# A change to a kernel

A Trainium2 kernel in raw Bass. Each change is traced through the code before it is run; then its result is given, and at the end why.

## The inputs

The reference program's inputs, by name, type and shape:

~~~text
L0_attn_x: float32 [2, 1024, 128]
L0_attn_Wq: float32 [128, 128]
L0_attn_Wk: float32 [8, 128]
L0_attn_Wv: float32 [8, 128]
L0_ffn_router_w: float32 [8, 128]
L0_ffn_router_b: float32 [8]
L0_ffn_gate_w: float32 [8, 128, 256]
L0_ffn_up_w: float32 [8, 128, 256]
L0_ffn_down_w: float32 [8, 256, 128]
L1_attn_Wq: float32 [256, 128]
L1_attn_Wk: float32 [256, 128]
L1_attn_Wv: float32 [1024, 128]
L1_attn_Wo: float32 [128, 1024]
L1_attn_g_weight: float32 [64]
L1_ffn_w_gate: int32 [384, 128]
L1_ffn_w_up: int32 [384, 128]
L1_ffn_w_down: int32 [128, 384]
~~~

## The kernel

This version passes the check below. Parts that the changes do not touch are left out, as marked.

~~~python
from contextlib import ExitStack
import numpy as np
import concourse.bass as bass
from concourse import mybir
F32, F32R, BF16, I32 = mybir.dt.float32, mybir.dt.float32r, mybir.dt.bfloat16, mybir.dt.int32
ALU = mybir.AluOpType
ACT = mybir.ActivationFunctionType
AX = mybir.AxisListType
P = 128
BATCH, SEQ = 2, 1024
TOKENS = BATCH * SEQ
TILES = TOKENS // P
CH = 512
CHUNKS = TOKENS // CH
TPC = CH // P
KT = SEQ // P
# ... lines 17 to 21 left out
HG = 4
GROUPS = H0 // HG
UNITS = CHUNKS * GROUPS
HEAD_TILES = 2
ROWS, SLOTS = P // HEAD_TILES, HG // HEAD_TILES
# ... lines 27 to 31 left out
MROW = DH0 * len(PRODUCTS0)
MARKS = 3
KROWS = MROW + MARKS
EXPERTS, DFF0 = 8, 256
# ... lines 36 to 39 left out
DISPATCH_TILES = KT
# ... lines 41 to 50 left out
class Norm:
    def __init__(self, nc, ctx, tag, buf):
        self.nc, self.b = nc, buf
        sem = lambda n: ctx.enter_context(nc.semaphore(f"{tag}_{n}"))
        self.stats, self.moments, self.logv, self.rstd = sem("stats"), sem("moments"), sem("logv"), sem("rstd")
        self.normed, self.turned, self.done, self.low = sem("normed"), sem("turned"), sem("xnT"), sem("low")
# ... lines 57 to 85 left out
    def scalar_rstd(self, act, c):
# ... lines 87 to 89 left out
        nc.scalar.activation(b["logv"][:, s], b["mv"][:, s, 1], ACT.Ln, bias=b["eps"][:, 0:1]).then_inc(self.logv, 1)
# ... lines 91 to 93 left out
    def scalar_rstd_several(self, act, c, n):
# ... lines 95 to 97 left out
        nc.scalar.activation(b["logv"][:, s], b["mv"][:, s, 1], ACT.Ln, bias=b["eps"][:, 0:1]).then_inc(self.logv, n)
# ... lines 99 to 101 left out
    def vector_rstd(self, dve, c, chained):
# ... lines 103 to 105 left out
        value, guess, square = (b["root"][:, n, :] for n in range(3))
# ... lines 107 to 117 left out
        nc.vector.scalar_tensor_tensor(out=b["rstd"][:, s], in0=square, scalar=1.5, in1=guess,
                                       op0=ALU.add, op1=ALU.mult).then_inc(self.rstd, 1)
    def vector_copy(self, dve, c, banks):
        dve.wait_ge(self.turned, c + 1)
        self.nc.vector.tensor_copy(self.b["xnT"][:, CH * c:CH * (c + 1)], banks[c % 2][:, :]).then_inc(self.done, 1)
    def tensor(self, pe, c, banks):
        nc, b = self.nc, self.b
        if c >= 2:
            pe.wait_ge(self.done, c - 1)
        for k in range(TPC):
            t = TPC * c + k
            pe.wait_ge(self.normed, t + 1)
            mm = nc.tensor.transpose(banks[c % 2][:, P * k:P * (k + 1)], self.row(t), b["ident"][:])
        mm.then_inc(self.turned, 1)
    def scalar_copy(self, act, c, banks):
        act.wait_ge(self.turned, c + 1)
        self.nc.scalar.activation(self.b["xnT"][:, CH * c:CH * (c + 1)], banks[c % 2][:, :],
                                  ACT.Copy).then_inc(self.done, 1)
    def scalar_high(self, act, c, bank, parts):
        act.wait_ge(self.turned, c + 1)
        self.nc.scalar.activation(parts[:, 0, CH * c:CH * (c + 1)], bank[:, :], ACT.Copy).then_inc(self.done, 1)
    def vector_low(self, dve, c, bank, parts):
        cols = slice(CH * c, CH * (c + 1))
        dve.wait_ge(self.done, c + 1)
        self.nc.vector.tensor_tensor(parts[:, 1, cols], bank[:, :], parts[:, 0, cols].bitcast(F32),
                                     ALU.subtract).then_inc(self.low, 1)
class Router:
    PARTS = (range(0, CHUNKS // 2), range(CHUNKS // 2, CHUNKS))
    LOGITS, SPOTS, COUNTS = 0, P, 2 * P
    def __init__(self, nc, sem, sb, xnT, norm, gates, spot):
        self.nc, self.xnT, self.norm = nc, xnT, norm
        self.gates, self.spot = gates, spot
        self.weights, self.bias = sb("rw_sb", [P, EXPERTS]), sb("rb_sb", [P, EXPERTS])
        self.rank = sb("rank", [P, EXPERTS])
        self.small = {n: sb(f"router_{n}", [P, TILES, EXPERTS]) for n in ("logit", "prob", "rest", "mark")}
        self.narrow = {n: sb(f"router_{n}", [P, TILES]) for n in ("max", "sum", "inv", "p1", "p2", "first")}
        self.sel = sb("router_sel", [P, 2, TILES, EXPERTS])
        self.chosen = sb("router_chosen", [P, DISPATCH_TILES, EXPERTS], BF16)
        self.picked = sb("router_picked", [P, 2, DISPATCH_TILES, EXPERTS])
        self.slot = sb("router_slot", [P, DISPATCH_TILES, EXPERTS])
        self.over, self.ahead = sb("router_over", [P, EXPERTS, DISPATCH_TILES]), sb("router_ahead", [P, EXPERTS, EXPERTS])
        self.tiles_of, self.start = sb("router_tiles", [P, EXPERTS]), sb("router_start", [P, EXPERTS])
        self.begun = sb("router_begun", [P, SLOT_TILES, EXPERTS - 1])
        self.owner, self.count = sb("router_owner", [P, 2, SLOT_TILES + 1], I32), sb("router_count", [P, SLOT_TILES])
        self.row = sb("router_row", [P, 2, DISPATCH_TILES])
# ... lines 163 to 168 stand in the diff
            sem(f"s_r_{n}") for n in ("chosen", "counts", "spot", "owner"))
        self.steps = 0
    def part_tiles(self, part):
        return slice(TPC * self.PARTS[part][0], TPC * (self.PARTS[part][-1] + 1))
    def gpsimd_constants(self, pool, tri, ident):
        nc = self.nc
        for e in range(EXPERTS):
            nc.gpsimd.memset(self.rank[:, e:e + 1], float(EXPERTS - e)).then_inc(self.s_rank, 1)
        nc.gpsimd.memset(self.ahead_rows[:, :, :], 0.0).then_inc(self.s_rank, 1)
        pool.wait_ge(self.s_rank, EXPERTS + 1)
        for e in range(1, EXPERTS):
            nc.gpsimd.memset(self.ahead_rows[:, e, 0:e], float(P)).then_inc(self.s_rank, 1)
        nc.gpsimd.iota(self.rows[:, :], [[P, SLOT_TILES]], base=0, channel_multiplier=0,
                       allow_small_or_imprecise_dtypes=True).then_inc(self.s_rank, 1)
        nc.gpsimd.memset(self.every[:, :], 1.0).then_inc(self.s_rank, 1)
        nc.gpsimd.tensor_tensor(self.before[:, :], tri[:, :], ident[:, :], ALU.subtract).then_inc(self.s_rank, 1)
        pool.wait_ge(self.s_rank, 2 * EXPERTS + 3)
    def tensor(self, pe, part, c, bank):
        pe.wait_ge(self.s_loaded, 32)
        pe.wait_ge(self.norm.done, c + 1)
        for t in range(TPC * c, TPC * (c + 1)):
            at = EXPERTS * (t - self.part_tiles(part).start)
            mm = self.nc.tensor.matmul(bank[:, at:at + EXPERTS], self.xnT[:, P * t:P * (t + 1)], self.weights[:],
                                       start=True, stop=True)
        mm.then_inc(self.s_logit, 1)
    def tensor_counts(self, pe, part, bank):
        pe.wait_ge(self.s_rank, 2 * EXPERTS + 3)
        pe.wait_ge(self.s_chosen, part + 1)
        count = DISPATCH_TILES * EXPERTS
        flat = self.chosen[:, :, :].rearrange("p t e -> p (t e)")
        self.nc.tensor.matmul(bank[:, self.SPOTS:self.SPOTS + count], self.before[:], flat, start=True, stop=False)
        for j in range(1, DISPATCH_TILES):
            self.nc.tensor.matmul(bank[:, self.SPOTS + EXPERTS * j:self.SPOTS + count], self.every[:],
                                  flat[:, 0:count - EXPERTS * j], start=False, stop=(j == DISPATCH_TILES - 1))
        for t in range(DISPATCH_TILES):
            mm = self.nc.tensor.matmul(bank[:, self.COUNTS:self.COUNTS + EXPERTS], self.every[:], self.chosen[:, t, :],
                                       start=(t == 0), stop=(t == DISPATCH_TILES - 1))
        mm.then_inc(self.s_counts, 1)
    def scalar_exp(self, act, part):
        s = self.part_tiles(part)
        act.wait_ge(self.s_shift, part + 1)
        self.nc.scalar.activation(self.small["prob"][:, s, :], self.small["logit"][:, s, :], ACT.Exp).then_inc(self.s_prob, 1)
    def chained(self, dve, instruction):
        self.steps += 1
        instruction.then_inc(self.s_route, 1)
        dve.wait_ge(self.s_route, self.steps)
    def views(self, part):
        s = self.part_tiles(part)
        count = s.stop - s.start
        wide = lambda name: self.narrow[name][:, s].unsqueeze(2).to_broadcast([P, count, EXPERTS])
        per_tile = lambda tile: tile[:].unsqueeze(1).to_broadcast([P, count, EXPERTS])
# ... lines 220 to 233 stand in the diff
        self.chained(dve, v.tensor_reduce(narrow["first"], small["mark"], axis=AX.X, op=ALU.max))
        self.chained(dve, v.tensor_tensor(small["sel1"], small["mark"], wide("first"), ALU.is_equal))
    def vector_second(self, dve, part):
        v = self.nc.vector
        small, narrow, wide, per_tile = self.views(part)
        self.chained(dve, v.scalar_tensor_tensor(out=small["rest"], in0=small["sel1"], scalar=BELOW, in1=small["logit"],
                                                 op0=ALU.mult, op1=ALU.add))
        self.chained(dve, v.tensor_reduce(narrow["p2"], small["rest"], axis=AX.X, op=ALU.max))
        self.chained(dve, v.tensor_tensor(small["mark"], small["rest"], wide("p2"), ALU.is_equal))
        self.chained(dve, v.tensor_tensor(small["mark"], small["mark"], per_tile(self.rank), ALU.mult))
        self.chained(dve, v.tensor_reduce(narrow["first"], small["mark"], axis=AX.X, op=ALU.max))
        self.chained(dve, v.tensor_tensor(small["sel2"], small["mark"], wide("first"), ALU.is_equal))
        v.tensor_tensor(self.chosen[:, :, :], small["sel1"], small["sel2"], ALU.add).then_inc(self.s_chosen, 1)
    def vector_shift(self, dve, part):
        v = self.nc.vector
        small, narrow, wide, per_tile = self.views(part)
        v.tensor_tensor(small["logit"], small["logit"], wide("max"), ALU.subtract).then_inc(self.s_shift, 1)
    def vector_gates(self, dve, part):
        v = self.nc.vector
        small, narrow, wide, per_tile = self.views(part)
        s = self.part_tiles(part)
        dve.wait_ge(self.s_prob, part + 1)
        self.chained(dve, v.tensor_reduce(narrow["sum"], small["prob"], axis=AX.X, op=ALU.add))
        self.chained(dve, v.reciprocal(narrow["inv"], narrow["sum"]))
        self.chained(dve, v.tensor_tensor(small["prob"], small["prob"], wide("inv"), ALU.mult))
        for j, name in enumerate(("p1", "p2")):
            self.chained(dve, v.tensor_tensor(small["mark"], self.sel[:, j, s, :], small["prob"], ALU.mult))
            self.chained(dve, v.tensor_reduce(narrow[name], small["mark"], axis=AX.X, op=ALU.add))
        self.chained(dve, v.tensor_tensor(narrow["sum"], narrow["p1"], narrow["p2"], ALU.add))
        self.chained(dve, v.reciprocal(narrow["inv"], narrow["sum"]))
        self.chained(dve, v.tensor_tensor(self.gates[:, 0, s], narrow["p1"], narrow["inv"], ALU.mult))
        self.chained(dve, v.tensor_tensor(self.gates[:, 1, s], narrow["p2"], narrow["inv"], ALU.mult))
    def vector_starts(self, dve, part, bank):
        v = self.nc.vector
        count = DISPATCH_TILES
        square = [P, EXPERTS, EXPERTS]
        totals = bank[:, self.COUNTS:self.COUNTS + EXPERTS]
        dve.wait_ge(self.s_counts, part + 1)
        self.chained(dve, v.tensor_tensor(self.over[:, :, :], totals.unsqueeze(2).to_broadcast([P, EXPERTS, count]),
                                          self.rows[:, 0:count].unsqueeze(1).to_broadcast([P, EXPERTS, count]), ALU.is_gt))
        self.chained(dve, v.tensor_reduce(self.tiles_of[:, :], self.over[:, :, :], axis=AX.X, op=ALU.add))
        self.chained(dve, v.tensor_tensor(self.ahead[:, :, :], self.tiles_of[:, :].unsqueeze(1).to_broadcast(square),
                                          self.ahead_rows[:, :, :], ALU.mult))
        self.chained(dve, v.tensor_reduce(self.start[:, :], self.ahead[:, :, :], axis=AX.X, op=ALU.add))
    def vector_spots(self, dve, part, bank):
        v = self.nc.vector
        s = self.part_tiles(part)
        count = DISPATCH_TILES
# ... lines 282 to 288 left out
        dve.wait_ge(self.s_spot, part + 1)
    def vector_owners(self, dve, part):
# ... lines 291 to 295 left out
        v.tensor_copy(self.owner[0:1, part, 0:SLOT_TILES], self.count[0:1, :]).then_inc(self.s_owner, 1)
class Dispatch:
    def __init__(self, nc, norm, x, gates, spot, router, returned, sorted_x, sorted_y, s_scatter, s_stored, s_gather, s_acc):
        self.nc, self.norm, self.x, self.gates, self.spot, self.router = nc, norm, x, gates, spot, router
# ... lines 300 to 304 left out
    def gpsimd_scatter(self, pool, h):
        pool.wait_ge(self.router.s_spot, h + 1)
        pool.wait_ge(self.norm.normed, DISPATCH_TILES * (h + 1))
        for t in range(DISPATCH_TILES):
            for j in range(2):
                self.nc.gpsimd.indirect_dma_start(self.sorted_x[h], self.row(h, t, j), self.norm.row(DISPATCH_TILES * h + t), None).then_inc(self.s_scatter, 16)
# ... lines 311 to 315 left out
    def gpsimd_gather(self, pool, h, tiles):
        self.wait_stored(pool, h)
        if h:
            pool.wait_ge(self.s_acc, 2 * DISPATCH_TILES * h)
# ... lines 320 to 322 left out
    def vector_add(self, dve, h, t):
        tile = DISPATCH_TILES * h + t
        dve.wait_ge(self.s_gather[t // 2], 64 * (h + 1))
        for j in range(2):
            self.nc.vector.scalar_tensor_tensor(out=self.x[:, tile, :], in0=self.returned[:, j, t, :],
                                                scalar=self.gates[:, j, tile:tile + 1], in1=self.x[:, tile, :],
                                                op0=ALU.mult, op1=ALU.add).then_inc(self.s_acc, 1)
# ... lines 330 to 342 left out
class Operands:
    GROUPS = (((0, 2), (2, 8)), ((0, 8),))
    FIRST = 4
# ... lines 346 to 365 left out
    def wait_group(self, engine, c):
        engine.wait_ge(self.s_group[c], OPERAND_COPIES * self.FIRST // 2)
    def groups(self, m):
        return self.GROUPS[self.place(m)[1]]
    def tensor_project(self, pe, m, bank):
        bt, half, c, which = self.place(m)
        first = SEQ * bt + CH * c
# ... lines 373 to 393 left out
    def copy_group(self, queue, m, n, signal, which_products=range(len(PRODUCTS1))):
        _, half, c, which = self.place(m)
        first, last = self.groups(m)[n]
        for i in which_products:
            queue.dma_start(self.arenas[half][DF * i:DF * (i + 1), which, first:last, CH * c:CH * (c + 1)],
                            self.slot(m)[DF * first:DF * last, PRODUCTS1[i][which], :]).then_inc(signal, 16)
# ... lines 400 to 416 left out
class Values:
    TILE_ORDER = (0, 3, 1, 2, 7, 6, 5, 4)
    def __init__(self, nc, sem, tokens, weights, tiles):
        self.nc, self.tokens, self.weights, self.tiles = nc, tokens, weights, tiles
# ... lines 421 to 426 left out
    def tensor(self, pe, n, bank):
        bt, half, kt = self.place(n)
        token, column = SEQ * bt + P * kt, CH * half
        for i, (xp, wp) in enumerate(((0, 0), (0, 1), (1, 0))):
            mm = self.nc.tensor.matmul(bank[:, :], self.tokens[:, xp, token:token + P], self.weights[:, wp, column:column + CH],
                                       start=(i == 0), stop=(i == 2))
        mm.then_inc(self.s_v, 1)
    def vector_copy(self, dve, n, bank):
        dve.wait_ge(self.s_v, n + 1)
        self.nc.vector.tensor_copy(self.tiles[self.place(n)[2]], bank[:, :]).then_inc(self.s_vcopy, 1)
def build(nc, x_in, wq0, wq0_first, wk0, wv0, marks0, rw, rb, gate_w, up_w, down_w, wqk1, wv1, wo1, g1, wg2, wu2, wd2, out):
    ctx = ExitStack()
    with ctx:
        def sb(name, shape, dt=F32):
            return ctx.enter_context(nc.sbuf_tensor(name, shape, dt))
        def sem(name):
            return ctx.enter_context(nc.semaphore(name))
# ... lines 444 to 452 left out
        pair_banks = [ctx.enter_context(nc.psum_tensor(f"pair{i}", [P, 2, CH], F32)) for i in range(2)]
# ... lines 454 to 465 left out
        s_gather = [sem(f"s_e_gather{t}") for t in range(DISPATCH_TILES // 2)]
# ... lines 467 to 478 left out
        norm_banks = [pair_banks[0][:, 0, :], pair_banks[1][:, 0, :]]
# ... lines 480 to 488 left out
        router = Router(nc, sem, sb_first, xnT, norms[1], gates, spot)
# ... lines 490 to 493 left out
        attention0 = first_attention(nc, ctx, sb_first, sem, b, norms, norm_banks, banks, pair_banks, router, expert_weights, dispatch,
# ... lines 495 to 503 left out
        mixture = experts(nc, ctx, sb_first, sem, b, values, tokens, probs, norms, norm_banks, banks, pair_banks, expert_weights, dispatch,
# ... lines 505 to 510 left out
        dense = feed_forward(nc, ctx, sb, sem, b, norms, norm_banks, banks, pair_banks, probs, w_int, w_out, tokens, s_scaled, s_added, s_log, out)
        attention1 = second_attention(nc, ctx, sb, sem, b, norms, norm_banks, banks, pair_banks, operands, probs, work,
# ... lines 513 to 543 left out
def first_attention(nc, ctx, sb, sem, b, norms, norm_banks, banks, pair_banks, router, expert_weights, dispatch,
# ... lines 545 to 547 left out
    q_op = arena[:, :].rearrange("r (u s n) -> r u s n", u=UNITS, s=SLOTS)
# ... lines 549 to 560 left out
    tops = sb("tops", [P, UNITS, TPC, HG])
# ... lines 562 to 567 left out
    norm, next_norm = norms[0], norms[1]
# ... lines 569 to 574 left out
    s_mx, s_red = sem("s_mx"), sem("s_red")
# ... lines 576 to 580 left out
    MAXES = TPC * HG
    EXPS = HG * KT
    NDMA = 16 * HEAD_TILES
    SETS = [(r, n) for r in range(HEAD_TILES) for n in range(len(PRODUCTS0))]
    COPIES = 16 * len(SETS)
# ... lines 586 to 606 stand in the diff
            ring += [("score", EXPS * u + HG * kt + h) for h in range(HG)]
    turn_of = {entry: e for e, entry in enumerate(ring)}
    def ring_bank(kind, n):
        return score_banks[turn_of[kind, n] % len(score_banks)]
    def turn_of_maximum(n):
        u, k = divmod(n - MAXES - EARLY, MAXES)
        return n + max(0, u - 1) + (1 if u >= 1 and k > OUTPUT_AFTER else 0)
    def turn_of_output(u):
        if u >= UNITS - 2:
            return MAXES * UNITS + u
        return turn_of_maximum(MAXES * (u + 2) + EARLY + OUTPUT_AFTER) + 1
    def output_bank(u):
        return banks[2][:, :] if u == UNITS - 1 else pair_banks[turn_of_output(u) % 2][:, 1, :]
    def item(n):
        u, i = divmod(n, MAXES)
# ... lines 622 to 628 left out
    def tensor(pe):
        def project_k(c, bank):
            pe.wait_ge(norm.done, c + 1)
# ... lines 632 to 635 left out
        def project_q(c, bank):
            pe.wait_ge(norm.done, c + 1)
            nc.tensor.matmul(bank[:, :], wq_sb[:], xnT[:, CH * c:CH * (c + 1)],
                             start=True, stop=True).then_inc(s_qproj, 1)
        def project_v(bt, bank):
            pe.wait_ge(norm.done, 2 * bt + 2)
# ... lines 642 to 645 left out
        def maximum(n, half):
            u, t, h = item(n)
            if half == 0:
# ... lines 649 to 652 left out
                pe.wait_ge(s_k, CHUNKS if u >= UNITS // 2 else 2)
                if turn_of_maximum(n) >= 2:
                    pe.wait_ge(s_red, turn_of_maximum(n) - 1)
            first_key = (u // (UNITS // 2)) * SEQ + half * CH
            mm = nc.tensor.matmul(pair_banks[turn_of_maximum(n) % 2][:, half, :], query_rows(u, h, MROW)[:, P * t:P * (t + 1)],
# ... lines 658 to 660 left out
        def wait_for_bank(kind, n):
            turn = turn_of[kind, n] - len(score_banks)
            if turn < 0:
                return
            reader, m = ring[turn]
            if reader == "score":
                pe.wait_ge(s_exp, m + 1)
            elif reader == "negated":
                pe.wait_ge(s_ncopied, m + 1)
            else:
                consumed(MIDDLE[m])
        def scores(u, kt, h):
            n = EXPS * u + HG * kt + h
            wait_for_bank("score", n)
            key = (u // (UNITS // 2)) * SEQ + P * kt
            nc.tensor.matmul(ring_bank("score", n)[:, :], k_op[row_tile(h, KROWS), key:key + P], query_rows(u, h, KROWS),
                             start=True, stop=True).then_inc(s_sc, 1)
        def values(u, kt, half):
            pe.wait_ge(s_exp, u * EXPS + HG * (kt + 1))
            tile = (u // (UNITS // 2)) * KT + kt
# ... lines 681 to 685 left out
            if half:
                mm.then_inc(s_pv, 1)
        def consumed(task):
            name, n = task
            if name == "query":
# ... lines 691 to 696 stand in the diff
                pe.wait_ge(s_v, n + 1)
        def perform(u):
            name, n = MIDDLE[u]
            bank = ring_bank("task", u)
            wait_for_bank("task", u)
            if name == "query":
# ... lines 703 to 708 stand in the diff
                project_v(n, bank)
        def negated(u, bank):
            pe.wait_ge(s_nparts, u + 1)
            for t in range(TPC):
                mm = nc.tensor.transpose(bank[:, :].bitcast(BF16)[0:MARKS * HG, P * t:P * (t + 1)],
                                         neg_parts[:, t, :, :, :].rearrange("p r n s -> p (r n s)"), ident16[:])
            mm.then_inc(s_nt, 1)
        def outputs(u):
            turn = turn_of_output(u)
            pe.wait_ge(s_pvcopy, u + 1)
            pe.wait_ge(s_red, turn - 1)
# ... lines 720 to 722 left out
        def unit(u):
            last = u == UNITS - 1
            def part_of_maximum(kt, n):
                n, half = MAXES * (u + 1) + EARLY + 2 * kt + n // 2, n % 2
                if n < UNITS * MAXES:
                    maximum(n, half)
            def part_of_values(kt, half):
                if kt:
                    if kt == 1 and u and half == 0:
                        pe.wait_ge(s_pvcopy, u)
                    values(u, kt - 1, half)
                elif u:
                    values(u - 1, KT - 1, half)
# ... lines 736 to 742 stand in the diff
                    negated(u + 1, ring_bank("negated", u + 1))
                scores(u, kt, 0)
                part_of_maximum(kt, 0)
# ... lines 746 to 754 stand in the diff
                scores(u, kt, 3)
                part_of_maximum(kt, 3)
# ... lines 757 to 766 stand in the diff
        pe.wait_ge(s_const, 3)
        for c in range(2):
            norm.tensor(pe, c, banks)
        pe.wait_ge(s_w0, 80)
        project_k(0, banks[3])
# ... lines 772 to 778 left out
        for n in range(MAXES + 2):
# ... lines 780 to 783 left out
        for n in range(MAXES + 2, MAXES + EARLY):
# ... lines 785 to 789 left out
        for u in range(UNITS):
            unit(u)
        for half in range(2):
            values(UNITS - 1, KT - 1, half)
        pe.wait_ge(s_red, turn_of_output(UNITS - 2) + 1)
    def tensor_last(pe):
        pe.wait_ge(s_pvcopy, UNITS)
        for t in range(TPC):
            mm = nc.tensor.transpose(output_bank(UNITS - 1)[:, P * t:P * (t + 1)], pv_sb[:, P * t:P * (t + 1)], ident[:])
        mm.then_inc(s_mx, 1)
    def scalar(act):
        def high_k(c, bank):
# ... lines 802 to 804 left out
            nc.scalar.activation(k_high[:], bank[:, :], ACT.Identity, bias=marks[:, 2:3]).then_inc(s_khi, 1)
# ... lines 806 to 835 left out
        def exponentials(u, kt):
            for h in range(HG):
# ... lines 838 to 840 left out
                bank = ring_bank("score", EXPS * u + HG * kt + h)
# ... lines 842 to 853 left out
        def perform(u):
            name, n = MIDDLE[u]
            bank = ring_bank("task", u)
            if name == "query":
                copy_q(n, bank)
            elif name == "turn":
                norm.scalar_copy(act, n, [bank, bank])
            elif name == "key":
                copy_k(n, bank)
            else:
                copy_v(n, bank)
# ... lines 865 to 871 stand in the diff
                exponentials(u, kt)
                if kt == 0 and u:
                    result(u - 1)
                if kt == 2 and u in NORM_UNIT:
                    norm.scalar_rstd(act, NORM_UNIT[u])
                if u == NEXT_RSTD and kt == 2:
                    next_norm.scalar_rstd_several(act, 0, 2)
                if last and kt == NEXT_EXP:
                    router.scalar_exp(act, 0)
                if last and kt == THIRD_RSTD:
                    next_norm.scalar_rstd(act, 2)
# ... lines 883 to 901 left out
        for r, n in SETS[1::2]:
            first = ROWS * r + DH0 * n
            act.dma_start(q_op[first:first + DH0, 0:GROUPS, :, :].rearrange("d u s n -> d (u s n)"),
                          q_parts[ROWS * r:ROWS * (r + 1), 0, PRODUCTS0[n][0], :]).then_inc(s_copied[0], 16)
        negated(0, banks[3])
        for u in range(UNITS):
            unit(u)
        result(UNITS - 1)
    def vector(dve):
        def rest_k(c, bank):
# ... lines 912 to 914 left out
            nc.vector.scalar_tensor_tensor(out=k_rest, in0=k_high[:], scalar=marks[:, 0:1],
                                           in1=bank[:, :], op0=ALU.mult, op1=ALU.add).then_inc(s_krest, 1)
        def operand_k(c):
            dve.wait_ge(s_kmid, c + 1)
            nc.vector.scalar_tensor_tensor(out=k_op[:, CH * c:CH * (c + 1)], in0=k_middle[:], scalar=marks[:, 1:2],
                                           in1=k_rest, op0=ALU.mult, op1=ALU.add).then_inc(s_k, 1)
        def rest_first(s, bank):
            dve.wait_ge(s_fhi, s + 1)
            nc.vector.scalar_tensor_tensor(out=first_rest[s], in0=first_high[:, s, :], scalar=marks[:, 3:4],
                                           in1=bank[:, :], op0=ALU.mult, op1=ALU.add).then_inc(s_frest, 1)
        def operand_first(s):
            dve.wait_ge(s_fmid, s + 1)
            nc.vector.scalar_tensor_tensor(out=q_first[:, s, :], in0=first_middle[:, s, :], scalar=marks[:, 4:5],
                                           in1=first_rest[s], op0=ALU.mult, op1=ALU.add).then_inc(s_first, 1)
# ... lines 929 to 931 left out
        def reduce(n):
            u, t, h = item(n)
            turn = turn_of_maximum(n)
            dve.wait_ge(s_mx, turn + 1)
            nc.vector.tensor_reduce(tops[:, u, t, h:h + 1], pair_banks[turn % 2][:, :, :], axis=AX.XY,
                                    op=ALU.max).then_inc(s_red, 1)
        def divide(u):
            turn = turn_of_output(u)
            bank = output_bank(u).rearrange("p (t h d) -> p t h d", t=TPC, h=HG)
            dve.wait_ge(s_mx, turn + 1)
# ... lines 942 to 945 left out
            nc.vector.tensor_tensor(ratio, bank[:, :, :, 0:DH0],
                                    recip[:, :, :].unsqueeze(3).to_broadcast([P, TPC, HG, DH0]), ALU.mult).then_inc(s_red, 1)
        def add_result(u):
            c, g = divmod(u, GROUPS)
            divide(u)
            dve.wait_ge(s_red, turn_of_output(u) + 1)
            cols = x[:, TPC * c:TPC * (c + 1), g * (HG * DH0):(g + 1) * (HG * DH0)].rearrange("p t (h d) -> p t h d", h=HG)
            nc.vector.tensor_tensor(cols, cols, ratio, ALU.add).then_inc(s_added, 1)
        def step(u):
            for k in range(MAXES):
                n = MAXES * (u + 1) + EARLY + k
                if n < UNITS * MAXES:
                    reduce(n)
                if k == 1 and u in NORM_UNIT:
                    dve.wait_ge(s_x[NORM_UNIT[u]], 16)
                    norm.statistics(dve, NORM_UNIT[u])
                if k == 1 and u in NEXT_STATISTICS:
                    dve.wait_ge(s_added, GROUPS * (NEXT_STATISTICS[u] + 1))
# ... lines 964 to 969 stand in the diff
        for c in range(2):
            norm.normalise(dve, c)
        dve.wait_ge(s_w0, 80)
        rest_k(0, banks[3])
# ... lines 974 to 979 left out
        operand_first(1)
        reduce(0)
        rest_q(0, banks[2])
        for n in range(1, MAXES + EARLY):
# ... lines 984 to 992 stand in the diff
        router.vector_spots(dve, 0, next_logits)
        router.vector_owners(dve, 0)
        dve.wait_ge(s_added, UNITS - GROUPS)
        next_norm.statistics(dve, 2)
        dve.wait_ge(s_added, UNITS - 2)
        add_result(UNITS - 2)
        router.vector_gates(dve, 0)
        next_norm.normalise(dve, 2)
        next_norm.vector_copy(dve, 2, [pair_banks[0][:, 1, :], None])
        add_result(UNITS - 1)
    def gpsimd(pool):
# ... lines 1004 to 1014 left out
        def key_operand(c):
            pool.wait_ge(s_kcopy, c - 1)
            nc.gpsimd.tensor_scalar(k_high[:], k_rest, marks[:, 2:3], None, ALU.add).then_inc(s_khi, 1)
# ... lines 1018 to 1020 left out
            nc.gpsimd.tensor_tensor(k_rest, k_rest, k_middle[:], ALU.add).then_inc(s_krest, 1)
# ... lines 1022 to 1026 left out
            nc.gpsimd.tensor_tensor(k_op[:, CH * c:CH * (c + 1)], k_rest, k_high[:], ALU.add).then_inc(s_k, 1)
        def add_ratio(u):
            c, g = divmod(u, GROUPS)
            pool.wait_ge(s_red, turn_of_output(u) + 1)
# ... lines 1031 to 1033 left out
            nc.gpsimd.tensor_tensor(cols, cols, ratio, ALU.add).then_inc(s_added, 1)
# ... lines 1035 to 1037 left out
        def parts(u):
# ... lines 1039 to 1041 left out
            pool.wait_ge(s_red, turn_of_maximum(MAXES * u + MAXES - 1) + 1)
# ... lines 1043 to 1046 left out
            nc.gpsimd.tensor_tensor(rest, top, view(0), ALU.add).then_inc(s_nrest, 1)
# ... lines 1048 to 1083 left out
        for u in range(UNITS - 1):
# ... lines 1085 to 1090 left out
            if u in NEXT_NORMALISE:
                c = NEXT_NORMALISE[u]
                next_norm.gpsimd_normalise(pool, c, lambda: pool.wait_ge(norm.turned, c + 3))
# ... lines 1094 to 1102 left out
    def sync(sp):
        def copies(c, sets):
            sp.wait_ge(s_qlo, c + 1)
            for r, n in sets:
                first = ROWS * r + DH0 * n
                sp.dma_start(q_op[first:first + DH0, GROUPS * c:GROUPS * (c + 1), :, :].rearrange("d u s n -> d (u s n)"),
                             q_parts[ROWS * r:ROWS * (r + 1), c % 2, PRODUCTS0[n][0], :]).then_inc(s_copied[c], 16)
        def rows(u):
            sp.wait_ge(s_ncopied, u + 1)
            for r in range(HEAD_TILES):
                first, each = ROWS * r + MROW, MARKS * SLOTS
# ... lines 1114 to 1123 left out
        for u in range(1, UNITS):
# ... lines 1125 to 1127 left out
            elif u - 1 in COPY_UNIT:
# ... lines 1129 to 1138 left out
        sp.wait_ge(s_ndma, NDMA * UNITS)
# ... lines 1140 to 1142 left out
def experts(nc, ctx, sb, sem, b, values, tokens, probs, norms, norm_banks, banks, pair_banks, weights, dispatch,
            operands, router, work, s_prod, s_y, s_results, s_wparts, early):
    x, ident = b["x"], b["ident"]
    S = SLOT_TILES
# ... lines 1147 to 1156 left out
    spare_banks = [pair_banks[n][:, 1, :] for n in range(2)]
    route_bank = spare_banks[0]
    norm, next_norm = norms[1], norms[2]
    LOAD_TILES = (3, 6, 7, 7)
    LOAD_STARTS = [sum(LOAD_TILES[:n]) for n in range(len(LOAD_TILES) + 1)]
    s_load = [sem(f"s_e_load{n}") for n in range(len(LOAD_TILES))]
    s_xt, s_xcopy, s_gu, s_silu, s_ht, s_htcopy, s_down = (
        sem(f"s_e_{n}") for n in ("xt", "xcopy", "gu", "silu", "ht", "htcopy", "down"))
# ... lines 1165 to 1171 stand in the diff
    BUILD_BANKS, VALUE_BANKS = (task_bank, spare_banks[0]), (spare_banks[1], down_bank)
    def sync(sp):
        def loads(h):
            sp.wait_ge(dispatch.s_scatter, dispatch.scattered(h))
            for g, signal in enumerate(s_load):
                first, last = LOAD_STARTS[g], LOAD_STARTS[g + 1]
                sp.dma_start(sorted_tiles[h][:, first:last, :],
                             dispatch.sorted_x[h][P * first:P * last, :].rearrange("(s p) d -> p s d", p=P)).then_inc(signal, 16)
# ... lines 1180 to 1189 left out
    def gpsimd(pool):
        dispatch.gpsimd_scatter(pool, 1)
        dispatch.gpsimd_gather(pool, 0, range(DISPATCH_TILES))
        for m in range(4):
            operands.gpsimd_low(pool, m)
    def tensor(pe, last_outputs):
        def turn(n):
            h, s = divmod(n, S)
            group = max(g for g in range(len(LOAD_TILES)) if LOAD_STARTS[g] <= s)
            pe.wait_ge(s_load[group], 16 * (h + 1))
            if n:
                pe.wait_ge(s_xcopy, n)
            nc.tensor.transpose(turn_bank[:, 0:P], sorted_tiles[h][:, s, :], ident[:]).then_inc(s_xt, 1)
# ... lines 1203 to 1223 left out
        def build(m):
            pe.wait_ge(next_norm.low, m // 2 + 1)
            pe.wait_ge(s_wparts, 3)
            if m >= 2:
                pe.wait_ge(operands.s_rest, m - 1)
            operands.tensor_project(pe, m, BUILD_BANKS[m % 2])
        def value(n):
# ... lines 1231 to 1236 stand in the diff
            pe.wait_ge(router.s_owner, h + 1)
            last = min(first + OWNERS, S)
            _, values_of = nc.values_load_multi_w_load_instructions(
# ... lines 1240 to 1251 stand in the diff
                owners += load_owners(h, len(owners) - S * h)
# ... lines 1253 to 1258 stand in the diff
                down(n - 2, owners[n - 2])
            if n + 2 < 2 * S:
# ... lines 1261 to 1266 stand in the diff
                if s in BUILD:
                    build(BUILD[s])
        down(2 * S - 2, owners[2 * S - 2])
        turn_hidden(2 * S - 1)
        down(2 * S - 1, owners[2 * S - 1])
        pe.wait_ge(s_y, 2 * S)
        for n in range(4):
            value(n)
    def scalar(act):
# ... lines 1276 to 1291 left out
        for n in range(2 * S):
# ... lines 1293 to 1298 left out
            if h:
                if s in TURN:
                    next_norm.scalar_high(act, TURN[s], spare_banks[TURN[s]], tokens)
# ... lines 1302 to 1312 left out
        router.scalar_exp(act, 1)
    def vector(dve):
        def slot_copy(n):
            dve.wait_ge(s_xt, n + 1)
            if n >= 3:
                dve.wait_ge(s_gu, n - 2)
            nc.vector.tensor_copy(slot_x[:, n % 3, :], turn_bank[:, 0:P]).then_inc(s_xcopy, 1)
        def product(n):
            dve.wait_ge(s_silu, n + 1)
            if n >= 2:
# ... lines 1323 to 1344 stand in the diff
                    router.vector_shift(dve, 1)
            else:
                if s in ADDS:
                    dispatch.vector_add(dve, 0, ADDS[s])
                if s in STATISTICS:
                    next_norm.statistics(dve, STATISTICS[s])
                if s in ROOTS:
                    next_norm.vector_rstd(dve, ROOTS[s], router.chained)
                if s in NORMALISE:
                    dve.wait_ge(dispatch.s_scatter, dispatch.scattered(0))
                    next_norm.normalise(dve, NORMALISE[s])
                if s in TURN:
                    next_norm.vector_low(dve, TURN[s], spare_banks[TURN[s]], tokens)
# ... lines 1358 to 1360 left out
        for n in range(4):
            values.vector_copy(dve, n, VALUE_BANKS[n % 2])
        router.vector_gates(dve, 1)
    return sync, gpsimd, tensor, scalar, vector
def second_attention(nc, ctx, sb, sem, b, norms, norm_banks, banks, pair_banks, operands, probs, work,
# ... lines 1366 to 1371 left out
    norm, next_norm = norms[2], norms[3]
# ... lines 1373 to 1376 left out
    ITEMS = [(0, 0), (0, 3), (0, 1), (0, 2), (1, 0), (1, 7), (1, 3), (1, 6), (1, 1), (1, 5), (1, 2), (1, 4)]
# ... lines 1378 to 1383 left out
    TASKS = {(0, 0): ("values", 4), (0, 1): ("values", 5), (0, 2): ("values", 6), (0, 3): ("values", 7),
             (1, 1): ("build", 4), (1, 7): ("build", 5), (2, 1): ("build", 6), (2, 7): ("build", 7),
             (3, 0): ("turn", 2), (3, 4): ("turn", 3), (3, 8): ("values", 8), (3, 10): ("values", 9),
# ... lines 1387 to 1547 left out
    def scalar(act):
        def square(g, i):
# ... lines 1550 to 1554 left out
            nc.scalar.activation(probs[:, i % 4, :, q0:CH], pair_banks[i % 2][:, :, q0:CH], ACT.Square,
                                 bias=1.0, scale=0.25).then_inc(s_square, 1)
# ... lines 1557 to 1563 left out
        def result_rstd(q):
# ... lines 1565 to 1567 left out
            nc.scalar.activation(rstd, banks[3][:, :], ACT.Ln, bias=b["eps"][:, 0:1]).then_inc(s_log, 1)
# ... lines 1569 to 1607 left out
    def vector(dve):
# ... lines 1609 to 1629 left out
        def values_copy(n):
            group, kt = n // KT, values.TILE_ORDER[n % KT]
            if group:
                last = max(i for i, (c, k) in enumerate(ITEMS) if k == kt)
                dve.wait_ge(s_sum, N * (GROUP_PAIRS * group - 1) + last + 1)
# ... lines 1635 to 1677 left out
        def add(bt, r, bank, count):
            dve.wait_ge(s_o, count)
            tiles = x[:, KT * bt + 4 * r:KT * bt + 4 * r + 4, :]
            nc.vector.tensor_tensor(tiles, bank[:, :].rearrange("p (t d) -> p t d", t=4), tiles, ALU.add).then_inc(s_added, 1)
# ... lines 1682 to 1696 left out
def feed_forward(nc, ctx, sb, sem, b, norms, norm_banks, banks, pair_banks, probs, w_int, w_out, x_ffn, s_scaled, s_added, s_log, out):
# ... lines 1698 to 1701 left out
    norm = norms[3]
# ... lines 1703 to 1705 left out
    def sync(sp):
        for n, tiles in enumerate(LEAVES):
            sp.wait_ge(s_sum, n + 1)
            sp.dma_start(out_dram[:, tiles, :], x[:, tiles, :]).then_inc(s_out, 16)
        sp.wait_ge(s_out, 16 * len(LEAVES))
    EARLY = 2
    LEAVES = [slice(TPC * c, TPC * (c + 1)) for c in range(CHUNKS - 1)] + [slice(TILES - 4, TILES - 2), slice(TILES - 2, TILES)]
# ... lines 1713 to 1743 left out
    def tensor(pe):
        norm.tensor(pe, 2, [banks[1], None])
        for c in range(EARLY):
            down(pe, c)
        pe.wait_ge(s_added, 4)
        norm.tensor(pe, 3, [None, banks[0]])
        for c in range(EARLY, CHUNKS):
            pe.wait_ge(norm.low, c + 1)
            for j in range(HT):
                gate_up(pe, c, j)
                if j == 0 and c > EARLY:
                    down(pe, c - 1)
        down(pe, CHUNKS - 1)
# ... lines 1757 to 1781 left out
    def vector(dve):
# ... lines 1783 to 1786 left out
        def add(n):
            c = min(n, CHUNKS - 1)
            dve.wait_ge(s_down, n + 1)
            tiles = LEAVES[n]
            first, last = tiles.start - TPC * c, tiles.stop - TPC * c
            nc.vector.tensor_tensor(x[:, tiles, :], down_bank(c, first)[:, P * first:P * last].rearrange("p (t d) -> p t d", d=P),
                                    x[:, tiles, :], ALU.add).then_inc(s_sum, 1)
# ... lines 1794 to 1841 left out
~~~

## The check

Each version is built for the chip and then run in the instruction-level simulator with its race detector on. The run must end, and the outputs must be finite and agree with the reference within bounds. A version can fail by a data race, a semaphore race, a deadlock, NaN or inf, wrong values, a read of memory that it has not written, or a refusal by the build. The simulator fills memory that was never written with NaN and refuses most reads of bytes that still belong to an earlier tile. The race detector takes semaphore waits and drains, with what follows from them, as order. Queue order serves between TensorE's matmuls and transposes, except in the row-tile case below; on another engine it does not order a compute instruction's write after an earlier compute instruction's read, whatever the distance. It also counts as data races, when nothing orders them, two engines on one PSUM bank and 32-partition quadrant, reads included; two matmuls from different row tiles of one tiling mode into one bank and quadrant; and two Pool instructions in which different Q7 cores both read or both write the same 16 partitions, the cores being counted from each operand's start partition. A wait on an engine's compute instruction covers its earlier compute instructions. Most reads of SBUF or PSUM bytes last written under another tensor's name are refused, padding included.

## Change 1, to the kernel above

~~~diff
--- before.py
+++ after.py
@@ -163,6 +163,7 @@
         self.rows, self.ahead_rows = sb("slot_rows", [P, SLOT_TILES]), sb("ahead_rows", [P, EXPERTS, EXPERTS])
         self.before, self.every = sb("before16", [P, P], BF16), sb("every16", [P, P], BF16)
         self.s_loaded = sem("s_router")
+        self.s_biased = sem("s_r_biased")
         self.s_rank, self.s_logit, self.s_shift, self.s_prob, self.s_route = (
             sem(f"s_r_{n}") for n in ("rank", "logit", "shift", "prob", "chain"))
         self.s_chosen, self.s_counts, self.s_spot, self.s_owner = (
@@ -220,14 +221,17 @@
         small = {n: t[:, s, :] for n, t in self.small.items()}
         small["sel1"], small["sel2"] = self.sel[:, 0, s, :], self.sel[:, 1, s, :]
         return small, {n: t[:, s] for n, t in self.narrow.items()}, wide, per_tile
-    def vector_first(self, dve, part, bank):
+    def vector_bias(self, dve, part, c, bank):
+        first = TPC * (c - self.PARTS[part][0])
+        tiles = self.small["logit"][:, TPC * c:TPC * (c + 1), :]
+        dve.wait_ge(self.s_logit, c + 1)
+        dve.wait_ge(self.s_rank, 2 * EXPERTS + 3)
+        self.nc.vector.tensor_tensor(tiles, bank[:, EXPERTS * first:EXPERTS * (first + TPC)].rearrange("p (t e) -> p t e", t=TPC),
+                                     self.bias[:].unsqueeze(1).to_broadcast([P, TPC, EXPERTS]), ALU.add).then_inc(self.s_biased, 1)
+    def vector_first(self, dve, part):
         v = self.nc.vector
         small, narrow, wide, per_tile = self.views(part)
-        count = DISPATCH_TILES
-        dve.wait_ge(self.s_logit, self.PARTS[part][-1] + 1)
-        dve.wait_ge(self.s_rank, 2 * EXPERTS + 3)
-        self.chained(dve, v.tensor_tensor(small["logit"], bank[:, 0:count * EXPERTS].rearrange("p (t e) -> p t e", t=count),
-                                          per_tile(self.bias), ALU.add))
+        dve.wait_ge(self.s_biased, self.PARTS[part][-1] + 1)
         self.chained(dve, v.tensor_reduce(narrow["max"], small["logit"], axis=AX.X, op=ALU.max))
         self.chained(dve, v.tensor_tensor(small["mark"], small["logit"], wide("max"), ALU.is_equal))
         self.chained(dve, v.tensor_tensor(small["mark"], small["mark"], per_tile(self.rank), ALU.mult))
@@ -586,21 +590,24 @@
     EARLY = 8
     FIRST_HEADS = (0, 2, 1, 3)
     ITEM_HEADS = (2, 0, 3, 1)
-    NEXT_STATISTICS, NEXT_RSTD, NEXT_NORMALISE = {9: 0, 10: 1}, 11, {11: 0, 12: 1}
-    NEXT_TURN, NEXT_LOGITS, NEXT_COUNTS, NEXT_EXP = 4, {5: 0, 6: 1}, 0, 0
+    NEXT_STATISTICS, NEXT_RSTD, NEXT_NORMALISE = {8: 0, 9: 1}, 10, {10: 0, 11: 1}
+    NEXT_COUNTS, NEXT_EXP = 5, 0
     THIRD_RSTD, THIRD_TURN = 4, 7
     FIRST_LOAD = 2
     next_logits = pair_banks[1][:, 1, :]
     NORM_UNIT = {0: 2, 1: 3}
     MIDDLE = {0: ("query", 1), 1: ("turn", 2), 2: ("turn", 3), 3: ("query", 2), 4: ("key", 2), 5: ("key", 3),
-              6: ("value", 1), 7: ("query", 3)}
+              6: ("value", 1), 7: ("query", 3), 11: ("next_turn", 0), 12: ("next_turn", 1), 13: ("logits", 0), 14: ("logits", 1)}
+    LAST_TASK_AT = 1
     COPY_UNIT = {1: 1, 4: 2, 8: 3}
     TASK_AT, NEG_AT, OUTPUT_AFTER = 4, 6, 5
     score_banks = (banks[0], banks[1], banks[3])
+    def task_at(u):
+        return LAST_TASK_AT if u == UNITS - 2 else TASK_AT
     ring = []
     for u in range(UNITS):
         for kt in range(KT):
-            if kt == TASK_AT and u in MIDDLE:
+            if u in MIDDLE and kt == task_at(u):
                 ring.append(("task", u))
             if kt == NEG_AT and u + 1 < UNITS:
                 ring.append(("negated", u + 1))
@@ -691,6 +698,10 @@
                 pe.wait_ge(s_qcopy, n)
             elif name == "turn":
                 pe.wait_ge(norm.done, n + 1)
+            elif name == "next_turn":
+                pe.wait_ge(next_norm.done, n + 1)
+            elif name == "logits":
+                pe.wait_ge(router.s_biased, n + 1)
             elif name == "key":
                 pe.wait_ge(s_kcopy, n - 1)
             else:
@@ -703,6 +714,10 @@
                 project_q(n, bank)
             elif name == "turn":
                 norm.tensor(pe, n, [bank, bank])
+            elif name == "next_turn":
+                next_norm.tensor(pe, n, [bank, bank])
+            elif name == "logits":
+                router.tensor(pe, 0, n, bank)
             elif name == "key":
                 project_k(n, bank)
             else:
@@ -736,7 +751,7 @@
             for kt in range(KT):
                 if kt == 0:
                     pe.wait_ge(s_ndma, NDMA * (u + 1))
-                if kt == TASK_AT and u in MIDDLE:
+                if u in MIDDLE and kt == task_at(u):
                     perform(u)
                 if kt == NEG_AT and not last:
                     wait_for_bank("negated", u + 1)
@@ -746,9 +761,8 @@
                 scores(u, kt, 1)
                 part_of_maximum(kt, 1)
                 part_of_values(kt, 0)
-                if u == UNITS - 2 and kt in NEXT_LOGITS:
-                    router.tensor(pe, 0, NEXT_LOGITS[kt], next_logits)
-                if last and kt == NEXT_COUNTS:
+                if u == UNITS - 2 and kt == NEXT_COUNTS:
+                    pe.wait_ge(s_red, turn_of_maximum(MAXES * UNITS - 1) + 1)
                     router.tensor_counts(pe, 0, next_logits)
                 scores(u, kt, 2)
                 part_of_maximum(kt, 2)
@@ -757,10 +771,6 @@
                 part_of_values(kt, 1)
                 if 2 * kt + 1 == OUTPUT_AFTER and u:
                     outputs(u - 1)
-                if u == UNITS - 2 and kt == NEXT_TURN:
-                    pe.wait_ge(s_red, turn_of_maximum(MAXES * UNITS - 1) + 1)
-                    for c in range(2):
-                        next_norm.tensor(pe, c, norm_banks)
                 if last and kt == THIRD_TURN:
                     pe.wait_ge(s_red, turn_of_output(UNITS - 2) + 1)
                     next_norm.tensor(pe, 2, [pair_banks[0][:, 1, :], None])
@@ -865,7 +875,7 @@
         def unit(u):
             last = u == UNITS - 1
             for kt in range(KT):
-                if kt == TASK_AT and u in MIDDLE:
+                if u in MIDDLE and kt == task_at(u) and MIDDLE[u][0] not in ("next_turn", "logits"):
                     perform(u)
                 if kt == NEG_AT and not last:
                     negated(u + 1, ring_bank("negated", u + 1))
@@ -964,6 +974,12 @@
                     next_norm.statistics(dve, NEXT_STATISTICS[u])
                 if k == OUTPUT_AFTER and u:
                     divide(u - 1)
+                if u in MIDDLE and k == 2 * task_at(u) - 1:
+                    name, c = MIDDLE[u]
+                    if name == "next_turn":
+                        next_norm.vector_copy(dve, c, [ring_bank("task", u)] * 2)
+                    if name == "logits":
+                        router.vector_bias(dve, 0, c, ring_bank("task", u))
         for c in range(2):
             dve.wait_ge(s_x[c], 16)
             norm.statistics(dve, c)
@@ -984,9 +1000,7 @@
             reduce(n)
         for u in range(UNITS - 1):
             step(u)
-        for c in range(2):
-            next_norm.vector_copy(dve, c, norm_banks)
-        router.vector_first(dve, 0, next_logits)
+        router.vector_first(dve, 0)
         router.vector_second(dve, 0)
         router.vector_shift(dve, 0)
         router.vector_starts(dve, 0, next_logits)
@@ -1165,7 +1179,7 @@
     LOAD_AFTER = 14
     COPY_AFTER = SLOT_TILES + 17
     OWNERS = 4
-    COUNTS, SPOTS, OWNED = 1, 1, 3
+    TURN3, LOGITS, FIRST, SECOND, COUNTS, STARTS, SPOTS, OWNED = 0, 1, 1, 2, 3, 3, 4, 6
     ADDS = {6: 0, 8: 1, 9: 2, 10: 3, 13: 4, 14: 5, 15: 6, 16: 7}
     STATISTICS, ROOTS, NORMALISE, TURN = {11: 0, 17: 1}, {12: 0, 18: 1}, {13: 0, 19: 1}, {14: 0, 20: 1}
     BUILD = {15: 0, 16: 1, 21: 2, 22: 3}
@@ -1231,6 +1245,7 @@
             if n >= 2:
                 pe.wait_ge(values.s_vcopy, n - 1)
             values.tensor(pe, n, VALUE_BANKS[n % 2])
+        turn(0)
         last_outputs(pe)
         pe.wait_ge(weights.s_loaded, 48 * EXPERTS)
         def load_owners(h, first):
@@ -1240,12 +1255,8 @@
                 router.owner[0:1, h, first:last], engines=[mybir.EngineType.PE], min_val=0, max_val=EXPERTS - 1,
                 skip_runtime_bounds_check_because="an owner counts the true ones of seven comparisons")
             return list(values_of)
-        router.tensor(pe, 1, 2, route_bank)
-        norm.tensor(pe, 3, spare_banks)
-        router.tensor(pe, 1, 3, route_bank)
         owners = load_owners(0, 0)
-        for n in range(2):
-            turn(n)
+        turn(1)
         for n in range(2 * S):
             h, s = divmod(n, S)
             if s % OWNERS == OWNERS - 2 and len(owners) < S * (h + 1):
@@ -1253,6 +1264,8 @@
             if n == S - 1:
                 owners += load_owners(1, 0)
             gate_up(n, owners[n])
+            if n == 0:
+                router.tensor(pe, 1, 2, route_bank)
             if n == COUNTS:
                 router.tensor_counts(pe, 1, route_bank)
             if n >= 2:
@@ -1261,6 +1274,10 @@
                 turn(n + 2)
             if n:
                 turn_hidden(n - 1)
+            if n == TURN3:
+                norm.tensor(pe, 3, spare_banks)
+            if n == LOGITS:
+                router.tensor(pe, 1, 3, route_bank)
             if h:
                 if s in TURN:
                     next_norm.tensor(pe, TURN[s], spare_banks)
@@ -1323,22 +1340,29 @@
                 dve.wait_ge(s_ht, n - 1)
             nc.vector.tensor_tensor(hidden[:, n % 2, :], silu[:, n % 2, :], gate_up_banks[n % 2][:, DFF0:2 * DFF0],
                                     ALU.mult).then_inc(s_prod, 1)
+        slot_copy(0)
         dve.wait_ge(s_results, UNITS)
         norm.statistics(dve, 3)
+        slot_copy(1)
         norm.normalise(dve, 3)
-        norm.vector_copy(dve, 3, spare_banks)
-        for n in range(2):
-            slot_copy(n)
-        router.vector_first(dve, 1, route_bank)
-        router.vector_second(dve, 1)
         for n in range(2 * S):
             h, s = divmod(n, S)
             product(n)
             if n + 2 < 2 * S:
                 slot_copy(n + 2)
             if h == 0:
+                if s == TURN3:
+                    norm.vector_copy(dve, 3, spare_banks)
+                if s == LOGITS:
+                    for c in (2, 3):
+                        router.vector_bias(dve, 1, c, route_bank)
+                if s == FIRST:
+                    router.vector_first(dve, 1)
+                if s == SECOND:
+                    router.vector_second(dve, 1)
+                if s == STARTS:
+                    router.vector_starts(dve, 1, route_bank)
                 if s == SPOTS:
-                    router.vector_starts(dve, 1, route_bank)
                     router.vector_spots(dve, 1, route_bank)
                 if s == OWNED:
                     router.vector_owners(dve, 1)
~~~

### Trace

1. The hunks, in order.
 - Router constructor: new semaphore `s_biased`.
 - `vector_bias(part, c, bank)`: adds the bias one chunk (4 tiles, 32 columns) at a time, from a PSUM bank into `small["logit"]`. `vector_first` loses its bank and waits on `s_biased`.
 - `first_attention` constants: statistics, rstd and normalise one unit earlier. `MIDDLE` gains tasks at units 11 to 14, and `task_at` gives 1 at unit 14.
 - `consumed` and `perform` on PE: cases `next_turn` and `logits` in ring banks (`banks[0]`, `banks[1]`, `banks[3]`).
 - PE `unit`: counts move to unit 14, kt 5, behind an `s_red` wait. The old turns into `norm_banks` go.
 - ACT `unit`: skips the new tasks. DVE `step`: does their copies and biases. The copies after the steps go.
 - `experts` constants, PE and DVE: `turn(0)` before `last_outputs`; chunk-2 logits, chunk-3 turn, chunk-3 logits and routing spread over slots 0 to 6.

2. Sizes. `UNITS - 2` must be the 14 of `MIDDLE`, since `task_at` pairs it with the last task, so UNITS = 16 and GROUPS = 4; MAXES = 16. `PARTS` is (0,1) and (2,3). `s_biased` reaches 1 and 2 for part 0, then 3 and 4 for part 1. `vector_first` waits for 2 and then 4, so the counts agree. Whether a free semaphore remains cannot be added up from the printed lines.

3. Do the earlier statistics starve? `NEXT_STATISTICS` at step 9 waits `s_added >= 8`, that is units 0 to 7. `divide(7)` runs in step 8 at k = 5, so its ratio exists before step 9. The place of `add_ratio` in the Pool loop is left out. The rstd for both chunks is on ACT at unit 10, kt 2, after both statistics.

4. Does the `next_turn` task deadlock at unit 11? PE performs it at the start of kt 4. DVE reaches `k == 2 * task_at(u) - 1` = 7 after `reduce` of the maximum that PE issues within kt 3. DVE then waits `turned >= 1`, which PE gives without further help from DVE. The third ring entry after the task calls `consumed`, hence `pe.wait_ge(next_norm.done, n + 1)`, which that copy raises. At unit 14 the task is at kt 1 and the DVE work at k = 1, whose maximum is issued in kt 0. No cycle forms.

5. Could the copy overwrite `xnT` while projections read it? The last first-layer projection is ("query", 3) at unit 7. The DVE copy waits on a later PE `turned`, and a wait on PE covers its earlier instructions, so the write follows those reads.

6. Part 0 logits: chunk 0 at unit 13 and chunk 1 at unit 14, each in its own ring bank. The bias reads after `s_logit >= c + 1`, and the bank's next writer waits `s_biased >= c + 1`. Here a per-chunk wait is sufficient, because the other chunk's matmuls are not going into the bank being read.

7. Counts at unit 14, kt 5. `turn_of_maximum(255)`: divmod(231, 16) = (14, 7), giving 255 + 13 + 1 = 269, so the wait is `s_red >= 270`. Turn 269 is the last maximum in `pair_banks[1]`, which frees `next_logits`. Then `s_chosen >= 1` comes from `vector_second(0)`, after step 14. Step 14 needs maxima up to kt 3 and `outputs(13)` at kt 2, all ahead of the counts. No deadlock.

8. `turn(0)` ahead of `last_outputs`. It waits `s_load[0] >= 16`, which needs scatter 0, hence `s_spot >= 1` and `normed >= 8`. DVE gives the former in `vector_spots(0)` before `add_result(15)`, which is what awaits `last_outputs`. `turn_bank` is defined in a left-out line; whether it coincides with `banks[2]` cannot be decided.

9. Slot 0 in `experts`. PE: `gate_up(0)`, `router.tensor(pe, 1, 2, route_bank)`, `turn(2)`, then `norm.tensor(pe, 3, spare_banks)`. `route_bank` is `pair_banks[0][:, 1, :]`, last read by `vector_copy(2)`; `norm.done >= 3` covers that. The chunk-2 matmuls fill columns 0 to 31 and raise `s_logit` to 3. The chunk-3 turn goes to `spare_banks[1]`, and `normed >= 16` places it after DVE's part 0 reads of that bank. DVE: `product(0)`, `slot_copy(2)`, `vector_copy(3)`, which raises `done` to 4.

10. Slot 1. PE: `gate_up(1)`, `turn(3)`, `turn_hidden(0)`, then `router.tensor(pe, 1, 3, route_bank)`, columns 32 to 63 of the same bank, raising `s_logit` to 4. DVE: `product(1)`, `slot_copy(3)`, then `for c in (2, 3): router.vector_bias(dve, 1, c, route_bank)`. For c = 2 the wait is `dve.wait_ge(self.s_logit, c + 1)`, that is 3, met since slot 0.
 Is the c = 2 read of `route_bank` ordered with the chunk-3 writes? DVE's latest PE waits are `s_silu >= 2` (through ACT, after `gate_up(1)`) and `s_xt >= 4` (`turn(3)`). Both precede the chunk-3 matmuls on PE.

11. The opposite direction: does PE hold chunk 3 until the c = 2 bias is done? `router.tensor` waits `s_loaded >= 32` and `norm.done >= 4`. The latter is raised by `vector_copy(3)` in slot 0, before the bias. `turn_hidden(0)` can need at most product 0, issued earlier. No PE wait names `s_biased` in part 1. So DVE reads columns 0 to 31 while PE may write columns 32 to 63 of one bank on all 128 partitions. Disjoint columns do not help: the Trainium skill's PSUM page says a different address in the same bank and quadrant still collides. The removed `vector_first` wait, `PARTS[part][-1] + 1` = 4, covered both chunks before any read.

12. The remaining slots. Counts at slot 3 wait `s_chosen >= 2`, raised in DVE slot 2 after both biases, so they are ordered. `vector_starts(1)` at slot 3 waits `s_counts >= 2`; PE's slot-3 counts need nothing that DVE does after slot 2. Spots at 4 and owners at 6 precede `load_owners(1, 0)` at the end of the first half. No cycle.

13. Weighing. No printed line shows a deadlock or a stale operand. The unordered pair is in every schedule: the chunk-2 bias read of `pair_banks[0][:, 1, :]` against the chunk-3 logit matmuls, with no semaphore path in either direction. The values would probably come out right, yet the race detector should report a PSUM bank conflict between DVE and PE. The forecast is a data race in `experts` at slot 1.

Verdict before the run: it fails with a data race (chance of passing: 5 in 100).

### Result

The version failed with a data race.

~~~text
PsumBankConflict: PSUM bank conflict (core 0): DVE READ(pair0) and the earlier PE WRITE(pair0) both use PSUM bank 5, partitions 0-31, and nothing orders them: the earlier instruction is PE instruction #2274 and engine DVE is only synchronized with PE instructions through #2268.
Prior Instruction I-5352 :  PE Matmult out=[dt.float32@pair0_set+568:[[1024, 128], [1, 8]]] in=[dt.float32@rw_sb_set:[[8, 128], [1, 8]], dt.float32@xnT_set+1920:[[2048, 128], [1, 128]]] start_tensor_calc=True stop_tensor_calc=True tile_size=(128, 128) tile_position=(0, 0)  update:S[s_r_logit]++1
Current Instruction I-12439 : DVE TensorTensor wait:S[s_r_rank]>=19 out=[dt.float32@router_logit_set+64:[[128, 128], [1, 32]]] in=[dt.float32@pair0_set+512:[[1024, 128], [1, 32]], dt.float32@rb_sb_set:[[8, 128], [0, 4], [1, 8]]] op=AluOpType.add  update:S[s_r_biased]++1
~~~

## Trying a fix

Step 11 found it: DVE's read at pair0+512 into router_logit+64 is the chunk-2 bias; PE #2274, writing pair0+568 from xnT+1920, is chunk 3's last logit matmul. DVE knows PE only through #2268. Both chunks share route_bank, so DVE must await both before either read.

~~~diff
--- before.py
+++ after.py
@@ -1355,4 +1355,5 @@
                     norm.vector_copy(dve, 3, spare_banks)
                 if s == LOGITS:
+                    dve.wait_ge(router.s_logit, CHUNKS)
                     for c in (2, 3):
                         router.vector_bias(dve, 1, c, route_bank)
~~~

`s_logit` reaches 4 only with chunk 3's last matmul, so both bias reads follow all logit writes. PE needs `norm.done >= 4`, product 0 and slot copies, all issued earlier by DVE, so no cycle forms. Part 0 keeps its per-chunk waits in separate ring banks. The remaining risk is a later fault from slot 2 onward, in the moved counts, spots or owners, that the first stop hid; the printed waits there look complete. Chance of passing: 88 in 100.

The patched version passed the check.

The run confirms that waiting for all four `s_logit` increments removes the conflict and creates no deadlock in the check; the patched version was not run on a chip. The patch cures the fault. It gives up the chance for the chunk 2 bias to run before chunk 3's matmuls end; a PE wait for `s_biased >= 3` before those matmuls would be another place. That PE needs "product 0" rests on left-out lines of `turn_hidden`.

## Why change 1 failed

Two engines on one PSUM bank and quadrant need an order, reads included: the check states this rule. The Trainium skill's PSUM page makes it real on trn2: disjoint columns still raise `PSUM_COLLISION`, and colliding reads mostly return wrong data. A chip is harmed whenever the two overlap; that is not run. Before the change, `self.PARTS[part][-1] + 1` held the only read of the logits until both chunks were written.

The trace in hindsight. Steps 10 and 11 decided the case, and the run bore them out.

Step 9 has one false ground: "`normed >= 16` places it after DVE's part 0 reads". The first of the four transposes waits only for 13 and the last for 16; 13 already follows those reads in DVE's order, so the conclusion stands.

The 269 and 270 of step 7 recount. Step 8 left `turn_bank` open and step 2 the semaphore count; the patched version's pass shows that neither fails this check. Step 11's bound on `turn_hidden(0)` rested on left-out lines.

To carry over. When one read of a PSUM bank behind a wait for all its matmuls is split into reads per chunk, check that the later chunks' matmuls do not write the same bank and quadrant unordered with the earlier read; disjoint columns do not separate them.
